# Start of the attention phase: earlier row statistics and earlier loading of transposed x, with moved SBUF buffers and reordered block normalisation

A Trainium2 kernel in raw Bass, reviewed for correctness before it was run.

## The reference

~~~python
import numpy as np
import jax
import jax.numpy as jnp
def _softmax(x, axis=-1):
    return jax.nn.softmax(x, axis=axis)
def _gelu(x):
    return jax.nn.gelu(x, approximate=True)
def _silu(x):
    return jax.nn.silu(x)
def _sigmoid(x):
    return jax.nn.sigmoid(x)
def _layernorm(x, axis=-1, eps=1e-05):
    m = jnp.mean(x, axis=axis, keepdims=True)
    v = jnp.var(x, axis=axis, keepdims=True)
    return (x - m) / jnp.sqrt(v + eps)
def _scatter_add(tgt, idx, src, axis=0):
    return tgt.at[idx].add(src)
def _segment_sum(src, seg, n):
    return jax.ops.segment_sum(src, seg, n)
kernel_name = 'mk_sandwich_d1_jaxref_r4_050e3d'
def setup_inputs(seed: int=0):
    np.random.seed(seed)
    _w = jnp.asarray
    def _L0_attn_setup():
        import jax, jax.numpy as jnp
        import numpy as np
        H = 1024
        D = H // 4
        key = jax.random.key(seed)
        k1, k2, k3, k4, k5 = jax.random.split(key, 5)
        x = jax.random.normal(k1, (4, 1024, H), dtype=jnp.float32)
        s_in = 1.0 / np.sqrt(H)
        Wqkv = jax.random.normal(k2, (H, 3 * D), dtype=jnp.float32) * s_in
        bqkv = jax.random.normal(k3, (3 * D,), dtype=jnp.float32) * 0.01
        Wo = jax.random.normal(k4, (D, H), dtype=jnp.float32) * (1.0 / np.sqrt(D))
        bo = jax.random.normal(k5, (H,), dtype=jnp.float32) * 0.01
        return {'x': x, 'Wqkv': Wqkv, 'bqkv': bqkv, 'Wo': Wo, 'bo': bo}
    _L0_attn_in = _L0_attn_setup()
    def _L0_ffn_setup():
        import jax, jax.numpy as jnp
        import numpy as np
        D = 1024
        F = 2752
        B, S = (4, 512)
        key = jax.random.key(seed)
        k_x, k_g, k_u, k_d = jax.random.split(key, 4)
        scale = 0.02
        return {'x': jax.random.normal(k_x, (B, S, D), dtype=jnp.float32), 'W_gate': jax.random.normal(k_g, (F, D), dtype=jnp.float32) * scale, 'W_up': jax.random.normal(k_u, (F, D), dtype=jnp.float32) * scale, 'W_down': jax.random.normal(k_d, (D, F), dtype=jnp.float32) * scale}
    _L0_ffn_in = _L0_ffn_setup()
    _d = {'L0_attn_x': _L0_attn_in['x'], 'L0_attn_Wqkv': _L0_attn_in['Wqkv'], 'L0_attn_bqkv': _L0_attn_in['bqkv'], 'L0_attn_Wo': _L0_attn_in['Wo'], 'L0_attn_bo': _L0_attn_in['bo'], 'L0_ffn_W_gate': _L0_ffn_in['W_gate'], 'L0_ffn_W_up': _L0_ffn_in['W_up'], 'L0_ffn_W_down': _L0_ffn_in['W_down']}
    _x0 = _d['L0_attn_x']
    _d['L0_attn_x'] = jax.random.normal(jax.random.fold_in(jax.random.key(seed), 1), (1, 2048, 1024), dtype=_x0.dtype)
    del _x0
    return _d
def reference(L0_attn_x, L0_attn_Wqkv, L0_attn_bqkv, L0_attn_Wo, L0_attn_bo, L0_ffn_W_gate, L0_ffn_W_up, L0_ffn_W_down):
    def _L0_attn_ref(x, Wqkv, bqkv, Wo, bo):
        import jax, jax.numpy as jnp
        import numpy as np
        H = 1024
        D = H // 4
        B, S, C = x.shape
        d = C // 4
        qkv = jnp.einsum('bsc,cf->bsf', x, Wqkv) + bqkv
        qkv = qkv.reshape(B, S, 3, d)
        q, k, v = (qkv[:, :, 0], qkv[:, :, 1], qkv[:, :, 2])
        scale = 1.0 / jnp.sqrt(jnp.float32(d)).astype(x.dtype)
        attn = jnp.einsum('bqd,bkd->bqk', q, k) * scale
        attn = jax.nn.softmax(attn, axis=-1)
        out = jnp.einsum('bqk,bkd->bqd', attn, v)
        return jnp.einsum('bqd,dc->bqc', out, Wo) + bo
    def _L0_ffn_ref(x, W_gate, W_up, W_down):
        import jax, jax.numpy as jnp
        import numpy as np
        D = 1024
        F = 2752
        B, S = (4, 512)
        out_shape = x.shape[:-1] + (W_down.shape[0],)
        xt = x.reshape(-1, x.shape[-1])
        up = xt @ W_up.T
        gate = jax.nn.silu(xt @ W_gate.T)
        y = gate * up @ W_down.T
        return y.reshape(out_shape)
    x = L0_attn_x
    x = x + _layernorm(_L0_attn_ref(_layernorm(x, axis=-1), L0_attn_Wqkv, L0_attn_bqkv, L0_attn_Wo, L0_attn_bo), axis=-1)
    x = x + _layernorm(_L0_ffn_ref(_layernorm(x, axis=-1), L0_ffn_W_gate, L0_ffn_W_up, L0_ffn_W_down), axis=-1)
    return x
_drawn_inputs = setup_inputs
def setup_inputs(seed=0):
    import zlib
    import numpy as np
    out = dict(_drawn_inputs(seed))
    spreads = {}
    factors = {}
    for name, (base, spread) in spreads.items():
        noise = np.random.default_rng([zlib.crc32(name.encode()), seed]).standard_normal(out[name].shape)
        drawn = base * np.exp(spread * noise) if base else spread * noise
        out[name] = jnp.asarray(drawn.astype(out[name].dtype))
    for name, factor in factors.items():
        out[name] = (out[name] * factor).astype(out[name].dtype)
    return out
~~~

## The kernel before

This version passed the check below.

Parts that the change does not touch are left out, as marked.

~~~python
import concourse.bass as bass
from concourse import mybir
F32 = mybir.dt.float32
F32R = mybir.dt.float32r
ACT = mybir.ActivationFunctionType
ALU = mybir.AluOpType
AX = mybir.AxisListType
P = 128
S = 2048
C = 1024
D = 256
F = 2752
EPS = 1e-5
BANK = 512
KC = C // P
KD = D // P
WT = 3 * KD
TILES = S // P
BLOCK = 512
TPB = BLOCK // P
BLOCKS = S // BLOCK
FULL = F // P
REST = F - FULL * P
HALF = C // BANK
ITEM = 2048
CPI = ITEM // BANK
DOWN = (FULL - 1) // CPI
UPS = FULL + 1
ITEMS = UPS + HALF * (DOWN + 1)
HIGH, LOW = 0, 1
assert 2 * REST == P and FULL == CPI * DOWN + 1 and ITEMS % 2 == 0
def transformer_block(nc, x, xt, wqkv, bqk, bv, wo, bo, wffn, out):
    KB = 1024
    base = -(-nc.sbuf_base // 64) * 64
    def at(name, kb, shape, dt=F32):
        return nc.alloc_sbuf_tensor_at(name, [P] + shape, dt, offset=base + int(kb * KB))
    q_t = at("q_t", 0, [KD, S])
    k_t = at("k_t", 16, [KD, 2, S], F32R)
    v = at("v", 48, [TILES, 2, D], F32R)
    xn_t = at("xn_t", 80, [2, KC, BLOCK], F32R)
    wqkv_raw = at("wqkv_raw", 112, [WT, KC, P])
    xt_f32 = at("xt_f32", 112, [KC, BLOCK])
    norm_rows = at("norm_rows", 128, [2, BLOCK])
    x_tile = at("x_tile", 136, [TPB, C])
    v_half = at("v_half", 152, [D])
    v_sum = at("v_sum", 153, [2, D])
    bv_sb = at("bv_sb", 155, [D])
    wqk = at("wqk", 156, [2, KC, 2 * D], F32R)
    wv = at("wv", 188, [KC, 2, D], F32R)
    probs_t = at("probs_t", 80, [2, TILES, P], F32R)
    x1_tile = at("x1_tile", 96, [C])
    x_res = at("x_res", 100, [C])
    bo_sb = at("bo_sb", 104, [C])
    wo_sb = at("wo_sb", 112, [2, KD, C], F32R)
    wo_raw = at("wo_raw", 128, [KD, C])
    probs = at("probs", 136, [S])
    q_tile = at("q_tile", 144, [2, KD, P], F32R)
    o_half = at("o_half", 146, [D])
    o_sum = at("o_sum", 147, [D])
    o_t = at("o_t", 108, [2, KD, P], F32R)
    t_tile = at("t_tile", 0, [TPB, C])
    x1n_t = at("x1n_t", 16, [2, KC, BLOCK], F32R)
    y_tile = at("y_tile", 48, [TPB, C])
    h_t = at("h_t", 64, [FULL, 2, BLOCK], F32R)
    h_rest = at("h_rest", 64 + 4 * FULL, [BLOCK], F32R)
    silu_sb = at("silu_sb", 150, [2, BLOCK])
    h_f32 = at("h_f32", 154, [BLOCK])
    w_raw = at("w_raw", 156, [2, ITEM])
    w_sb = at("w_sb", 172, [2, 2, ITEM], F32R)
    ident = at("ident", 204, [P])
    small = [204.5]
    def tiny(name, shape):
# ... lines 73 to 77 left out
        return t
    bqk_sb = tiny("bqk_sb", [2 * KD])
    minus_half = tiny("minus_half", [1])
    eps = tiny("eps", [1])
# ... lines 82 to 87 left out
    ps = nc.alloc_psum_tensor("ps", [P, 8, BANK], F32)
    x1_dram = nc.dram_tensor("x1_dram", [S, C], F32)
    stats_dram = nc.dram_tensor("stats_dram", [BLOCKS, 2, BLOCK], F32)
    sem = nc.alloc_semaphore
    class Norm:
        def __init__(self, name, places):
            self.places = places
            self.stats = tiny(name + "_stats", [places, 2, 6])
            self.moments = tiny(name + "_moments", [2, places])
            self.var_eps = tiny(name + "_var_eps", [places])
            self.rstd = tiny(name + "_rstd", [places])
            self.stats_done = sem(name + "_stats_done")
            self.moments_done = sem(name + "_moments_done")
            self.eps_added = sem(name + "_eps_added")
            self.rstd_done = sem(name + "_rstd_done")
    norm_x = Norm("norm_x", TPB)
    norm_a = Norm("norm_a", 1)
    norm_t = Norm("norm_t", TPB)
    norm_y = Norm("norm_y", TPB)
    ident_cleared, ident_ready, scalars_set = sem("ident_cleared"), sem("ident_ready"), sem("scalars_set")
    bqk_loaded, bv_loaded, bo_loaded = sem("bqk_loaded"), sem("bv_loaded"), sem("bo_loaded")
    wqkv_loaded = [sem(f"wqkv_loaded{m}") for m in range(WT)]
    wqkv_high, wqkv_low = sem("wqkv_high"), sem("wqkv_low")
    wo_loaded, wo_high, wo_low = sem("wo_loaded"), sem("wo_high"), sem("wo_low")
    x_loaded = [sem(f"x_loaded{i}") for i in range(TPB)]
    xn_done, xt_ready, xt_high, xt_low = sem("xn_done"), sem("xt_ready"), sem("xt_high"), sem("xt_low")
    rows_loaded, xt_loaded = sem("rows_loaded"), sem("xt_loaded")
    stats_stored, norm_rows_loaded = sem("stats_stored"), sem("norm_rows_loaded")
    xt_centred, xt_normed, v_halfway = sem("xt_centred"), sem("xt_normed"), sem("v_halfway")
    qk_ready, q_copied, k_high, k_low = sem("qk_ready"), sem("q_copied"), sem("k_high"), sem("k_low")
    v_ready, v_halved, v_summed = sem("v_ready"), sem("v_halved"), sem("v_summed")
# ... lines 119 to 123 left out
    pv_ready, o_halved, o_ready = sem("pv_ready"), sem("o_halved"), sem("o_ready")
    ot_ready, ot_high, ot_low = sem("ot_ready"), sem("ot_high"), sem("ot_low")
    a_ready, a_copied, a_normed = sem("a_ready"), sem("a_copied"), sem("a_normed")
    x_res_loaded, x1_ready = sem("x_res_loaded"), sem("x1_ready")
    stored = sem("stored")
    w_loaded = [sem("w_loaded0"), sem("w_loaded1")]
    w_high, w_low, item_used = sem("w_high"), sem("w_low"), sem("item_used")
    t_loaded = [sem(f"t_loaded{i}") for i in range(TPB)]
    r_loaded = sem("r_loaded")
    x1n_done, x1t_ready = sem("x1n_done"), sem("x1t_ready")
    x1t_high, x1t_low = sem("x1t_high"), sem("x1t_low")
    gate_ready, silu_done, prod_done = sem("gate_ready"), sem("silu_done"), sem("prod_done")
    h_high, h_low, rest_split = sem("h_high"), sem("h_low"), sem("rest_split")
    y_ready, y_copied, y_normed, y_added = sem("y_ready"), sem("y_copied"), sem("y_normed"), sem("y_added")
    def cols(i, width=P):
        return bass.ds(i * width, width) if type(i) is not int else slice(i * width, (i + 1) * width)
    def three(pe, dst, stat, mov, first, last):
        pe.matmul(dst, stat(HIGH), mov(HIGH), start=first, stop=False)
        pe.matmul(dst, stat(HIGH), mov(LOW), start=False, stop=False)
        return pe.matmul(dst, stat(LOW), mov(HIGH), start=False, stop=last)
    SHORT = UPS + DOWN
    half_items = (0, SHORT, SHORT + 1)
    with nc.Block() as block:
        @block.sync
        def _(sp):
            for i in range(TPB):
                sp.dma_start(x_tile[:, i, :], x[i * P:(i + 1) * P, :]).then_inc(x_loaded[i], 16)
            for m in range(WT):
                sp.dma_start(wqkv_raw[:, m, :, :], wqkv[m]).then_inc(wqkv_loaded[m], 16)
            sp.dma_start(bqk_sb[:], bqk[:, :]).then_inc(bqk_loaded, 16)
            sp.dma_start(bv_sb[:], bv[:, :]).then_inc(bv_loaded, 16)
            def load_rows(b):
                rows = x[bass.ds(b * BLOCK, BLOCK), :].rearrange("(p i) c -> p i c", i=TPB)
                sp.dma_start(x_tile[:], rows).then_inc(rows_loaded, 16)
            def load_block(b, more):
                sp.wait_ge(xt_low, b * (2 * TPB))
                sp.dma_start(xt_f32[:], xt[b]).then_inc(xt_loaded, 16)
                sp.wait_ge(norm_x.rstd_done, b * TPB + TPB)
                for part, stat in ((0, norm_x.moments[:, 0, :]), (1, norm_x.rstd[:, :])):
                    sp.dma_start(stats_dram[b, part, :].rearrange("(p i) -> p i", i=TPB),
                                 stat).then_inc(stats_stored, 16)
                sp.wait_ge(stats_stored, b * 32)
                sp.dma_start(norm_rows[:], stats_dram[b].partition_broadcast(P)).then_inc(norm_rows_loaded, 16)
                if more:
                    load_rows(b + 1)
            sp.wait_ge(xt_ready, 2 * TPB)
            load_rows(1)
            sp.wait_ge(wqkv_low, WT)
            with sp.Fori(1, BLOCKS - 1) as b:
                load_block(b, True)
            load_block(BLOCKS - 1, False)
            sp.wait_ge(xt_normed, KC * (BLOCKS - 1))
            sp.dma_start(wo_raw[:], wo[:, :, :]).then_inc(wo_loaded, 16)
            sp.wait_ge(v_low, TILES)
            sp.dma_start(bo_sb[:], bo[:, :]).then_inc(bo_loaded, 16)
            def load_item(s, slot):
                if type(s) is int and s in half_items:
                    sp.dma_start(w_raw[:, slot, 0:ITEM // 2], wffn[s, :, 0:ITEM // 2]).then_inc(w_loaded[slot], 16)
                else:
                    sp.dma_start(w_raw[:, slot, :], wffn[s, :, :]).then_inc(w_loaded[slot], 16)
            def load_residual(t):
                sp.dma_start(x_res[:], x[bass.ds(t * P, P), :]).then_inc(x_res_loaded, 16)
            def store_x1(t):
                sp.wait_ge(x1_ready, t + 1)
                sp.dma_start(x1_dram[bass.ds(t * P, P), :], x1_tile[:]).then_inc(stored, 16)
            def next_residual(t):
                sp.wait_ge(stored, t * 16 + 16)
                load_residual(t + 1)
            load_residual(0)
            load_item(0, 0)
            load_item(1, 1)
            with sp.Fori(0, TILES - TPB) as t:
                store_x1(t)
                next_residual(t)
            def load_t(b, i):
                sp.dma_start(t_tile[:, i, :], x1_dram[bass.ds(b * BLOCK + i * P, P), :]).then_inc(t_loaded[i], 16)
            def load_r(b, i):
                sp.dma_start(t_tile[:, i, :], x1_dram[bass.ds(b * BLOCK + i * P, P), :]).then_inc(r_loaded, 16)
            def tick(b, s, slot):
                sp.wait_ge(w_low, b * (2 * ITEMS) + s * 2 + 2)
# ... lines 204 to 207 left out
            for i in range(TPB):
                load_t(0, i)
            with sp.Fori(TILES - TPB, TILES - 1) as t:
                store_x1(t)
                next_residual(t)
            store_x1(TILES - 1)
            sp.wait_ge(stored, 16 * TILES)
            def up(b, post):
# ... lines 216 to 221 left out
                if post is not None:
                    with sp.Fori(0, TPB) as i:
                        tick(b, i * 2 + 2, 0)
                        tick(b, i * 2 + 3, 1)
                        sp.wait_ge(y_added, post * TPB + i + 1)
                        sp.dma_start(out[bass.ds(post * BLOCK + i * P, P), :], y_tile[:, i, :]).then_inc(stored, 16)
                with sp.Fori(0 if post is None else TPB, FULL // 2) as p:
                    tick(b, p * 2 + 2, 0)
                    tick(b, p * 2 + 3, 1)
            def down(b, more):
                if more:
                    sp.wait_ge(x1t_ready, b * (2 * TPB) + 2 * TPB)
                    for i in range(TPB):
                        load_t(b + 1, i)
                else:
                    for i in range(TPB):
                        load_r(b, i)
                for s in range(UPS, ITEMS if more else ITEMS - 2):
                    tick(b, s, s % 2)
            up(0, None)
            with sp.Fori(0, BLOCKS - 1) as b:
                down(b, True)
                up(b + 1, b)
            down(BLOCKS - 1, False)
            row = (BLOCKS - 1) * BLOCK
            for i in range(TPB - 1):
                sp.wait_ge(y_added, (BLOCKS - 1) * TPB + i + 1)
# ... lines 249 to 254 left out
        def _(pool):
# ... lines 256 to 262 left out
            def rstd(norm, n, i):
                pool.wait_ge(norm.moments_done, n + 1)
                pool.tensor_tensor(norm.var_eps[:, i:i + 1], norm.moments[:, 1, i:i + 1], eps[:],
                                   ALU.add).then_inc(norm.eps_added, 1)
                pool.wait_ge(norm.eps_added, n + 1)
# ... lines 268 to 273 left out
            def sum_y(b, i):
                pool.wait_ge(r_loaded, b * (16 * TPB) + 16 * TPB)
                pool.wait_ge(y_normed, b * TPB + i + 1)
                pool.tensor_tensor(y_tile[:, i, :], y_tile[:, i, :], t_tile[:, i, :], ALU.add).then_inc(y_added, 1)
            with pool.Fori(0, BLOCKS) as b:
                for i in range(TPB):
                    rstd(norm_x, b * TPB + i, i)
            with pool.Fori(0, TILES - 3) as t:
                rstd(norm_a, t, 0)
                sum_x1(t)
# ... lines 284 to 292 left out
            def outputs(b):
                with pool.Fori(0, TPB) as i:
                    rstd(norm_y, b * TPB + i, 0)
                    sum_y(b, i)
            with pool.Fori(0, BLOCKS - 1) as b:
                for i in range(TPB):
                    rstd(norm_t, b * TPB + (TPB + i), i)
# ... lines 300 to 305 left out
        def _(act):
            def split_wqkv(m):
                act.wait_ge(wqkv_loaded[m], 16)
                if m < 2 * KD:
                    dst = wqk[:, HIGH, :, cols(m)]
                else:
                    dst = wv[:, :, HIGH, cols(m - 2 * KD)]
                act.copy(dst, wqkv_raw[:, m, :, :]).then_inc(wqkv_high, 1)
            def xt_group(n, i, g):
                act.wait_ge(xt_ready, n * 2 + (g + 1))
                act.copy(xn_t[:, HIGH, 4 * g:4 * g + 4, cols(i)],
                         ps[:, 6 + g, :].rearrange("p (k t) -> p k t", k=4)).then_inc(xt_high, 1)
            def xt_piece(n, i, g):
                if g == 0:
                    act.wait_ge(v_halfway, n + 1)
                else:
                    act.wait_ge(v_ready, n + 1)
                act.copy(xn_t[:, HIGH, 4 * g:4 * g + 4, cols(i)],
                         xt_f32[:, 4 * g:4 * g + 4, cols(i)]).then_inc(xt_high, 1)
            def qk_out(b):
                for m in range(2 * KD):
                    act.wait_ge(qk_ready, b * (2 * KD) + (m + 1))
                    d = m % KD
                    if m < KD:
                        act.activation(q_t[:, d, cols(b, BLOCK)], ps[:, m, :], ACT.Identity,
                                       bias=bqk_sb[:, m:m + 1]).then_inc(q_copied, 1)
                    else:
                        act.activation(k_t[:, d, HIGH, cols(b, BLOCK)], ps[:, m, :], ACT.Identity,
                                       bias=bqk_sb[:, m:m + 1]).then_inc(k_high, 1)
            def v_out(n, i):
                act.wait_ge(v_summed, n + 1)
                act.copy(v[:, n, HIGH, :], v_sum[:, i % 2, :]).then_inc(v_high, 1)
            for i in range(TPB):
                xt_group(i, i, 0)
                xt_group(i, i, 1)
                if i == 1:
                    split_wqkv(0)
            for m in range(1, WT):
                split_wqkv(m)
            act.wait_ge(bqk_loaded, 16)
            with act.Fori(0, BLOCKS - 1) as b:
                qk_out(b)
                act.wait_ge(xt_normed, b * KC + KC)
                for i in range(TPB):
                    xt_piece(b * TPB + i, i, 0)
                    if i > 0:
                        v_out(b * TPB + (i - 1), i - 1)
                    xt_piece(b * TPB + i, i, 1)
                v_out(b * TPB + (TPB - 1), TPB - 1)
            act.wait_ge(wo_loaded, 16)
            act.wait_ge(xt_low, 2 * TILES)
            act.copy(wo_sb[:, HIGH, :, :], wo_raw[:]).then_inc(wo_high, 1)
            qk_out(BLOCKS - 1)
            def q_split(t):
                if type(t) is not int or t > 0:
                    act.wait_ge(s_ready, t * 4)
                else:
                    act.wait_ge(q_copied, KD * BLOCKS)
                act.copy(q_tile[:, HIGH, :, :], q_t[:, :, cols(t)]).then_inc(q_high, 1)
            def split_item_high(b, s, slot, pair=None):
                whole = not (type(s) is int and s in half_items)
                pair = s // 2 if pair is None else pair
                act.wait_ge(w_loaded[slot], b * (16 * ITEMS // 2) + pair * 16 + 16)
                n = ITEM // 2
                if whole:
                    for p in (0, 1):
                        act.copy(w_sb[:, slot, HIGH, p * n:(p + 1) * n], w_raw[:, slot, p * n:(p + 1) * n]).then_inc(w_high, 1)
                else:
# ... lines 374 to 381 left out
            def exponentials(t):
                act.wait_ge(max_negated, t + 1)
                for g in range(4):
                    act.activation(probs[:, cols(g, BANK)], ps[:, g, :], ACT.Exp, bias=neg_max[:],
                                   scale=float(D) ** -0.5, accum_out=bank_sum[:, g:g + 1]).then_inc(exp_done, 1)
            def o_out(t):
                act.wait_ge(sum_inverted, t + 1)
                act.wait_ge(pv_ready, t + 1)
                act.activation(o_half[:], ps[:, 6, D:2 * D], ACT.Copy, scale=inv_sum[:]).then_inc(o_halved, 1)
            def attend(t, item=None):
                inner = type(t) is not int
# ... lines 393 to 410 left out
            attend(2, 1)
            with act.Fori(3, TILES - 1) as t:
                attend(t)
            attend(TILES - 1)
# ... lines 415 to 444 left out
            def up(b, first):
# ... lines 446 to 450 left out
                silu_rest(b)
                with act.Fori(0, FULL // 2) as p:
                    tick(b, p * 2 + 2, 0, p + 1)
                    silu(b, p * 2, 1)
                    tick(b, p * 2 + 3, 1, p + 2)
                    silu(b, p * 2 + 1, 0)
            def y_out(i, half, bank):
                act.copy(y_tile[:, i, cols(half, BANK)], ps[:, bank, :]).then_inc(y_copied, 1)
            def down(b, more):
                for s in range(UPS, ITEMS):
                    if s < ITEMS - 1 or more:
                        tick(b, s, s % 2)
                    if s == UPS:
                        silu(b, FULL - 1, 1)
                    if more and UPS < s <= UPS + TPB:
                        x1t_tile(b * TPB + (s - UPS - 1 + TPB), s - UPS - 1)
                    if s == SHORT + 1:
# ... lines 468 to 470 left out
                for i in range(TPB):
# ... lines 472 to 475 left out
                    y_out(i, 1, i)
            up(0, True)
            with act.Fori(0, BLOCKS - 1) as b:
                down(b, True)
                up(b + 1, False)
            down(BLOCKS - 1, False)
        @block.vector
        def _(dve):
            def row_stats(norm, i, src):
                for h in range(HALF):
                    dve.bn_stats(norm.stats[:, i, h, :], src[:, cols(h, BANK)]).then_inc(norm.stats_done, 1)
            def stats_in(norm, n):
                dve.wait_ge(norm.stats_done, n * 2 + 2)
            def moments(norm, i):
                dve.bn_aggr(norm.moments[:, :, i], norm.stats[:, i, :, :]).then_inc(norm.moments_done, 1)
            def normed(norm, n, i, src, done):
                dve.wait_ge(norm.rstd_done, n + 1)
                dve.tensor_scalar(src, src, norm.moments[:, 0, i:i + 1], norm.rstd[:, i:i + 1],
                                  ALU.subtract, ALU.mult).then_inc(done, 1)
            def low(dst, src, high):
                return dve.tensor_tensor(dst, src, high.bitcast(F32), ALU.subtract)
            def x_stats(i):
                dve.wait_ge(x_loaded[i], 16)
                row_stats(norm_x, i, x_tile[:, i, :])
            def x_normed(n, i):
                normed(norm_x, n, i, x_tile[:, i, :], xn_done)
            def split_wqkv(m):
                dve.wait_ge(wqkv_high, m + 1)
                if m < 2 * KD:
                    low(wqk[:, LOW, :, cols(m)], wqkv_raw[:, m, :, :], wqk[:, HIGH, :, cols(m)]).then_inc(wqkv_low, 1)
                else:
                    part = cols(m - 2 * KD)
                    low(wv[:, :, LOW, part], wqkv_raw[:, m, :, :], wv[:, :, HIGH, part]).then_inc(wqkv_low, 1)
            def xt_group(n, i, g):
                dve.wait_ge(xt_high, n * 2 + (g + 1))
                k = slice(4 * g, 4 * g + 4)
                low(xn_t[:, LOW, k, cols(i)], ps[:, 6 + g, :].rearrange("p (k t) -> p k t", k=4),
                    xn_t[:, HIGH, k, cols(i)]).then_inc(xt_low, 1)
            def norm_transposed(b):
                dve.wait_ge(xt_loaded, b * 16)
                dve.wait_ge(norm_rows_loaded, b * 16)
                for k in range(KC):
                    dve.tensor_tensor(xt_f32[:, k, :], xt_f32[:, k, :], norm_rows[:, 0, :],
                                      ALU.subtract).then_inc(xt_centred, 1)
                for k in range(KC):
                    dve.wait_ge(xt_centred, b * KC + (k + 1 - KC))
                    dve.tensor_tensor(xt_f32[:, k, :], xt_f32[:, k, :], norm_rows[:, 1, :],
                                      ALU.mult).then_inc(xt_normed, 1)
            def xt_piece(n, i, g):
                dve.wait_ge(xt_high, n * 2 + (g + 1))
                k = slice(4 * g, 4 * g + 4)
                low(xn_t[:, LOW, k, cols(i)], xt_f32[:, k, cols(i)], xn_t[:, HIGH, k, cols(i)]).then_inc(xt_low, 1)
            def k_split(b):
                for d in range(KD):
                    dve.wait_ge(k_high, b * KD + (d + 1))
                    m = KD + d
                    dve.scalar_tensor_tensor(out=k_t[:, d, LOW, cols(b, BLOCK)], in0=ps[:, m, :],
                                             scalar=bqk_sb[:, m:m + 1],
                                             in1=k_t[:, d, HIGH, cols(b, BLOCK)].bitcast(F32),
                                             op0=ALU.add, op1=ALU.subtract).then_inc(k_low, 1)
            def v_add(n, i):
                dve.wait_ge(v_ready, n + 1)
                bank = ps[:, 4 + i % 2, :]
                dve.tensor_tensor(v_half[:], bank[:, D:2 * D], bv_sb[:], ALU.add).then_inc(v_halved, 1)
                dve.wait_ge(v_halved, n + 1)
                dve.tensor_tensor(v_sum[:, i % 2, :], bank[:, 0:D], v_half[:], ALU.add).then_inc(v_summed, 1)
            def v_split(n, i):
                dve.wait_ge(v_high, n + 1)
                low(v[:, n, LOW, :], v_sum[:, i % 2, :], v[:, n, HIGH, :]).then_inc(v_low, 1)
            x_stats(0)
            stats_in(norm_x, 0)
            moments(norm_x, 0)
            for i in range(1, TPB):
                x_stats(i)
                stats_in(norm_x, i)
                moments(norm_x, i)
                x_normed(i - 1, i - 1)
                if i > 1:
                    xt_group(i - 2, i - 2, 0)
                    xt_group(i - 2, i - 2, 1)
            x_normed(TPB - 1, TPB - 1)
            split_wqkv(0)
            for i in (TPB - 2, TPB - 1):
                xt_group(i, i, 0)
                xt_group(i, i, 1)
            for m in range(1, WT):
                split_wqkv(m)
            dve.wait_ge(bqk_loaded, 16)
            dve.wait_ge(bv_loaded, 16)
            def block_stats(b):
                dve.wait_ge(rows_loaded, b * 16)
                for i in range(TPB):
                    row_stats(norm_x, i, x_tile[:, i, :])
                stats_in(norm_x, b * TPB + (TPB - 1))
            def block_moments():
                for i in range(TPB):
                    moments(norm_x, i)
            def project(b, more):
                norm_transposed(b + 1)
                k_split(b)
                for i in range(TPB):
                    xt_piece(b * TPB + (TPB + i), i, 0)
                    if i > 0:
                        v_split(b * TPB + (i - 1), i - 1)
                    xt_piece(b * TPB + (TPB + i), i, 1)
                    v_add(b * TPB + i, i)
                if more:
                    block_stats(b + 2)
                v_split(b * TPB + (TPB - 1), TPB - 1)
                if more:
                    block_moments()
            block_stats(1)
            block_moments()
            with dve.Fori(0, BLOCKS - 2) as b:
                project(b, True)
            project(BLOCKS - 2, False)
            dve.wait_ge(wo_high, 1)
            low(wo_sb[:, LOW, :, :], wo_raw[:], wo_sb[:, HIGH, :, :]).then_inc(wo_low, 1)
            k_split(BLOCKS - 1)
            def q_split(t):
                dve.wait_ge(q_high, t + 1)
                low(q_tile[:, LOW, :, :], q_t[:, :, cols(t)], q_tile[:, HIGH, :, :]).then_inc(q_low, 1)
            def split_item_low(b, s, slot):
                whole = not (type(s) is int and s in half_items)
                n = ITEM // 2
                for p in ((0, 1) if whole else (0,)):
                    dve.wait_ge(w_high, b * (2 * ITEMS) + s * 2 + (p + 1))
                    part = slice(p * n, (p + 1) * n)
                    low(w_sb[:, slot, LOW, part], w_raw[:, slot, part],
                        w_sb[:, slot, HIGH, part]).then_inc(w_low, 1 if whole else 2)
            def invert_sum(t):
                dve.wait_ge(exp_done, t * 4 + 4)
                dve.reduce_sum(row_sum[:], bank_sum[:], AX.X).then_inc(sum_done, 1)
                dve.wait_ge(sum_done, t + 1)
                dve.reciprocal(inv_sum[:], row_sum[:]).then_inc(sum_inverted, 1)
            def ot_split(t):
                dve.wait_ge(ot_high, t + 1)
                low(o_t[:, LOW, :, :], ps[:, 7, 0:D].rearrange("p (k t) -> p k t", k=KD),
                    o_t[:, HIGH, :, :]).then_inc(ot_low, 1)
            def maximum(t, g):
                dve.wait_ge(s_ready, t * 4 + (g + 1))
                dve.reduce_max(bank_max[:, g:g + 1], ps[:, g, :], AX.X).then_inc(bank_maxed, 1)
                if g == 3:
# ... lines 619 to 621 left out
                    dve.tensor_scalar(neg_max[:], row_max[:], -float(D) ** -0.5, None,
                                      ALU.mult).then_inc(max_negated, 1)
            def pt_split(t, g, bank):
                dve.wait_ge(pt_high, t * 4 + (g + 1))
# ... lines 626 to 632 left out
            def a_stats(t):
                dve.wait_ge(a_copied, t * 2 + 2)
                row_stats(norm_a, 0, x1_tile)
                stats_in(norm_a, t)
            def o_out(t):
                dve.wait_ge(o_halved, t + 1)
                dve.scalar_tensor_tensor(out=o_sum[:], in0=ps[:, 6, 0:D], scalar=inv_sum[:], in1=o_half[:],
                                         op0=ALU.mult, op1=ALU.add).then_inc(o_ready, 1)
            def a_norm(t):
                normed(norm_a, t, 0, x1_tile[:], a_normed)
            def t_stats(b, i):
                dve.wait_ge(t_loaded[i], b * 16 + 16)
                row_stats(norm_t, i, t_tile[:, i, :])
            def t_normed(b, i):
                normed(norm_t, b * TPB + i, i, t_tile[:, i, :], x1n_done)
            def first_block_moments(i):
                t_stats(0, i)
                stats_in(norm_t, i)
                moments(norm_t, i)
            def attend(t, item=None):
                inner = type(t) is not int
# ... lines 654 to 661 left out
                if inner or t >= 2:
# ... lines 663 to 666 left out
                    if inner:
                        q_split(t + 1)
                    moments(norm_a, 0)
                if item is not None:
                    split_item_low(0, item, item)
# ... lines 672 to 679 left out
            q_split(0)
            v_add(first, 0)
            v_split(first, 0)
            for g in range(4):
                maximum(0, g)
            q_split(1)
            for i in range(1, TPB):
                v_add(first + i, i)
                v_split(first + i, i)
            attend(1, 0)
            dve.wait_ge(bo_loaded, 16)
            attend(2, 1)
            with dve.Fori(3, TILES - 1) as t:
                attend(t)
            attend(last)
# ... lines 695 to 700 left out
            def t_stats_in(b, i):
                stats_in(norm_t, b * TPB + i)
            def t_pair(b, i):
                t_stats(b, i)
                t_stats_in(b, i)
                t_stats(b, i + 1)
                moments(norm_t, i)
                t_normed(b, i)
            def t_second(b, i):
                moments(norm_t, i)
                t_normed(b, i)
            invert_sum(last)
# ... lines 713 to 731 left out
            a_stats(last - 1)
            moments(norm_a, 0)
            a_norm(last - 1)
            def tick(b, s, slot):
# ... lines 736 to 739 left out
            def hidden(b, c, slot):
                dve.wait_ge(h_low, b * UPS + c + 1)
                dve.wait_ge(silu_done, b * UPS + c + 2)
                dve.wait_ge(item_used, b * ITEMS + c + 2)
                dve.tensor_tensor(h_f32[:], silu_sb[:, slot, :], ps[:, 2 * slot + 1, :], ALU.mult).then_inc(prod_done, 1)
                dve.wait_ge(prod_done, b * UPS + c + 2)
                dve.tensor_copy(h_t[:, c, HIGH, :], h_f32[:]).then_inc(h_high, 1)
                dve.wait_ge(h_high, b * UPS + c + 2)
                low(h_t[:, c, LOW, :], h_f32[:], h_t[:, c, HIGH, :]).then_inc(h_low, 1)
            def hidden_rest(b):
                up_half = slice(REST, P)
                dve.wait_ge(silu_done, b * UPS + 1)
                dve.tensor_tensor(h_f32[up_half, :], silu_sb[up_half, 0, :], ps[up_half, 0, :],
                                  ALU.mult).then_inc(prod_done, 1)
                dve.wait_ge(prod_done, b * UPS + 1)
                dve.tensor_copy(h_rest[0:REST, :], h_f32[up_half, :])
# ... lines 756 to 758 left out
            def y_stats(b, i):
                dve.wait_ge(y_copied, b * (2 * TPB) + i + (TPB + 1))
                row_stats(norm_y, 0, y_tile[:, i, :])
            def y_norm(b, i):
                normed(norm_y, b * TPB + i, 0, y_tile[:, i, :], y_normed)
            def up(b, post):
# ... lines 765 to 787 left out
                with dve.Fori(0 if post is None else TPB, FULL // 2) as p:
# ... lines 789 to 791 left out
                    hidden(b, p * 2 + 1, 0)
            def down(b, more):
                for s in range(UPS, ITEMS):
                    if more and s in (UPS + 1, UPS + 3):
# ... lines 796 to 806 left out
                    if not more and s == ITEMS - 2:
                        dve.wait_ge(y_copied, b * (2 * TPB) + TPB)
                        for i in range(TPB):
                            dve.bn_stats(norm_y.stats[:, i, 0, :], y_tile[:, i, 0:BANK]).then_inc(norm_y.stats_done, 1)
            up(0, None)
            with dve.Fori(0, BLOCKS - 1) as b:
# ... lines 813 to 816 left out
            def last_moments(i):
                dve.wait_ge(y_copied, b * (2 * TPB) + TPB + i + 1)
                dve.bn_stats(norm_y.stats[:, i, 1, :], y_tile[:, i, BANK:C]).then_inc(norm_y.stats_done, 1)
                dve.wait_ge(norm_y.stats_done, b * (2 * TPB) + TPB + i + 1)
                moments(norm_y, i)
            def last_normed(i, part):
                dve.wait_ge(norm_y.rstd_done, b * TPB + i + 1)
                dve.tensor_scalar(y_tile[:, i, part], y_tile[:, i, part], norm_y.moments[:, 0, i:i + 1],
                                  norm_y.rstd[:, i:i + 1], ALU.subtract, ALU.mult).then_inc(y_normed, 1)
            def last_sum(i, part, done):
                dve.wait_ge(y_normed, b * TPB + done)
# ... lines 828 to 842 left out
        def _(pe):
# ... lines 844 to 848 left out
            def xt_group(i, g):
                if g == 0:
                    pe.wait_ge(xn_done, i + 1)
                if i > 0:
                    pe.wait_ge(xt_low, i * 2 + (g - 1))
                transposes(6 + g, 4 * g, x_tile[:, i, :], 4).then_inc(xt_ready, 1)
            def qk(b):
                for m in range(2 * KD):
                    pe.wait_ge(wqkv_low, m + 1)
                    for k in range(KC):
                        if m == 0 and k % 4 == 0:
                            pe.wait_ge(xt_low, b * (2 * TPB) + (2 * TPB - 1 + k // 4))
                        last = three(pe, ps[:, m, :], lambda p: wqk[:, p, k, cols(m)], lambda p: xn_t[:, p, k, :],
                                     k == 0, k == KC - 1)
                    last.then_inc(qk_ready, 1)
            def project_v(n, i):
# ... lines 865 to 867 left out
                elif i == 1:
                    pe.wait_ge(xt_centred, (n - 1) * (KC // TPB) + 1)
                for k in range(KC):
                    pe.matmul(bank, xn_t[:, HIGH, k, cols(i)], wv[:, k, :, :], start=k == 0, stop=False)
# ... lines 872 to 879 left out
            with pe.Fori(0, BLOCKS - 1) as b:
                qk(b)
                pe.wait_ge(wqkv_low, WT)
                for i in range(TPB):
                    project_v(b * TPB + i, i)
# ... lines 885 to 960 left out
            def up(b, post):
# ... lines 962 to 989 left out
                with pe.Fori(0, FULL // 2) as p:
                    gate_up(p * 2 + 1, 0, True)
                    gate_up(p * 2 + 2, 1, True)
            def down(b, more):
                def add_chunk(bank, i, c, w, first):
                    return three(pe, ps[:, bank, :], lambda p: h_t[:, c, p, cols(i)], w, first, False)
# ... lines 996 to 1036 left out
def kernel(**inputs):
# ... lines 1038 to 1072 left out
    args = [nc.dram_tensor(name, value.shape, mybir.dt.from_np(value.dtype), kind="ExternalInput").ap()
            for name, value in arrays.items()]
    args.append(nc.dram_tensor("out", (S, C), F32, kind="ExternalOutput").ap())
# ... lines 1076 to 1079 left out
~~~

## The change

The change takes load latency out of the QKV projection's start. `wqkv_raw` moves under `v`, which frees `xt_f32` to be loaded without waiting for the weight split. A new buffer `rows_first`, placed under `q_t`, receives block 1's rows early, so their statistics can be taken between the weight splits. In each later block the next block's statistics run first in `project`. The sync queue exchanges the statistics, prefetches the next rows, and then loads the next transposed block.

~~~diff
--- before.py
+++ after.py
@@ -37,9 +37,10 @@
     q_t = at("q_t", 0, [KD, S])
     k_t = at("k_t", 16, [KD, 2, S], F32R)
     v = at("v", 48, [TILES, 2, D], F32R)
     xn_t = at("xn_t", 80, [2, KC, BLOCK], F32R)
-    wqkv_raw = at("wqkv_raw", 112, [WT, KC, P])
+    rows_first = at("rows_first", 0, [TPB, C])
+    wqkv_raw = at("wqkv_raw", 48, [WT, KC, P])
     xt_f32 = at("xt_f32", 112, [KC, BLOCK])
     norm_rows = at("norm_rows", 128, [2, BLOCK])
     x_tile = at("x_tile", 136, [TPB, C])
     v_half = at("v_half", 152, [D])
@@ -147,32 +148,41 @@
         @block.sync
         def _(sp):
             for i in range(TPB):
                 sp.dma_start(x_tile[:, i, :], x[i * P:(i + 1) * P, :]).then_inc(x_loaded[i], 16)
-            for m in range(WT):
+            def load_rows(b, dst):
+                rows = x[b * BLOCK:(b + 1) * BLOCK, :].rearrange("(p i) c -> p i c", i=TPB)
+                sp.dma_start(dst[:], rows).then_inc(rows_loaded, 16)
+            def load_wqkv(m):
                 sp.dma_start(wqkv_raw[:, m, :, :], wqkv[m]).then_inc(wqkv_loaded[m], 16)
-            sp.dma_start(bqk_sb[:], bqk[:, :]).then_inc(bqk_loaded, 16)
-            sp.dma_start(bv_sb[:], bv[:, :]).then_inc(bv_loaded, 16)
-            def load_rows(b):
-                rows = x[bass.ds(b * BLOCK, BLOCK), :].rearrange("(p i) c -> p i c", i=TPB)
-                sp.dma_start(x_tile[:], rows).then_inc(rows_loaded, 16)
-            def load_block(b, more):
-                sp.wait_ge(xt_low, b * (2 * TPB))
-                sp.dma_start(xt_f32[:], xt[b]).then_inc(xt_loaded, 16)
+            def exchange_stats(b):
                 sp.wait_ge(norm_x.rstd_done, b * TPB + TPB)
                 for part, stat in ((0, norm_x.moments[:, 0, :]), (1, norm_x.rstd[:, :])):
                     sp.dma_start(stats_dram[b, part, :].rearrange("(p i) -> p i", i=TPB),
                                  stat).then_inc(stats_stored, 16)
                 sp.wait_ge(stats_stored, b * 32)
+                if b > 1:
+                    sp.wait_ge(xt_normed, (b - 1) * KC)
                 sp.dma_start(norm_rows[:], stats_dram[b].partition_broadcast(P)).then_inc(norm_rows_loaded, 16)
-                if more:
-                    load_rows(b + 1)
+            def load_transposed(b):
+                sp.dma_start(xt_f32[:], xt[b]).then_inc(xt_loaded, 16)
+            load_wqkv(0)
+            load_wqkv(1)
+            load_rows(1, rows_first)
+            sp.dma_start(bqk_sb[:], bqk[:, :]).then_inc(bqk_loaded, 16)
+            sp.dma_start(bv_sb[:], bv[:, :]).then_inc(bv_loaded, 16)
+            for m in range(2, WT):
+                load_wqkv(m)
+            load_transposed(1)
             sp.wait_ge(xt_ready, 2 * TPB)
-            load_rows(1)
-            sp.wait_ge(wqkv_low, WT)
-            with sp.Fori(1, BLOCKS - 1) as b:
-                load_block(b, True)
-            load_block(BLOCKS - 1, False)
+            load_rows(2, x_tile)
+            exchange_stats(1)
+            for b in range(2, BLOCKS):
+                exchange_stats(b)
+                if b < BLOCKS - 1:
+                    load_rows(b + 1, x_tile)
+                sp.wait_ge(xt_low, b * (2 * TPB))
+                load_transposed(b)
             sp.wait_ge(xt_normed, KC * (BLOCKS - 1))
             sp.dma_start(wo_raw[:], wo[:, :, :]).then_inc(wo_loaded, 16)
             sp.wait_ge(v_low, TILES)
             sp.dma_start(bo_sb[:], bo[:, :]).then_inc(bo_loaded, 16)
@@ -342,8 +352,9 @@
                     split_wqkv(0)
             for m in range(1, WT):
                 split_wqkv(m)
             act.wait_ge(bqk_loaded, 16)
+            act.wait_ge(norm_x.stats_done, 2 * 2 * TPB)
             with act.Fori(0, BLOCKS - 1) as b:
                 qk_out(b)
                 act.wait_ge(xt_normed, b * KC + KC)
                 for i in range(TPB):
@@ -510,18 +521,15 @@
                 dve.wait_ge(xt_high, n * 2 + (g + 1))
                 k = slice(4 * g, 4 * g + 4)
                 low(xn_t[:, LOW, k, cols(i)], ps[:, 6 + g, :].rearrange("p (k t) -> p k t", k=4),
                     xn_t[:, HIGH, k, cols(i)]).then_inc(xt_low, 1)
-            def norm_transposed(b):
-                dve.wait_ge(xt_loaded, b * 16)
-                dve.wait_ge(norm_rows_loaded, b * 16)
-                for k in range(KC):
-                    dve.tensor_tensor(xt_f32[:, k, :], xt_f32[:, k, :], norm_rows[:, 0, :],
-                                      ALU.subtract).then_inc(xt_centred, 1)
-                for k in range(KC):
-                    dve.wait_ge(xt_centred, b * KC + (k + 1 - KC))
-                    dve.tensor_tensor(xt_f32[:, k, :], xt_f32[:, k, :], norm_rows[:, 1, :],
-                                      ALU.mult).then_inc(xt_normed, 1)
+            def centre(b, k):
+                dve.tensor_tensor(xt_f32[:, k, :], xt_f32[:, k, :], norm_rows[:, 0, :],
+                                  ALU.subtract).then_inc(xt_centred, 1)
+            def scale(b, k):
+                dve.wait_ge(xt_centred, b * KC + (k + 1 - KC))
+                dve.tensor_tensor(xt_f32[:, k, :], xt_f32[:, k, :], norm_rows[:, 1, :],
+                                  ALU.mult).then_inc(xt_normed, 1)
             def xt_piece(n, i, g):
                 dve.wait_ge(xt_high, n * 2 + (g + 1))
                 k = slice(4 * g, 4 * g + 4)
                 low(xn_t[:, LOW, k, cols(i)], xt_f32[:, k, cols(i)], xn_t[:, HIGH, k, cols(i)]).then_inc(xt_low, 1)
@@ -541,8 +549,36 @@
                 dve.tensor_tensor(v_sum[:, i % 2, :], bank[:, 0:D], v_half[:], ALU.add).then_inc(v_summed, 1)
             def v_split(n, i):
                 dve.wait_ge(v_high, n + 1)
                 low(v[:, n, LOW, :], v_sum[:, i % 2, :], v[:, n, HIGH, :]).then_inc(v_low, 1)
+            def block_stats(b, rows):
+                dve.wait_ge(rows_loaded, b * 16)
+                for i in range(TPB):
+                    row_stats(norm_x, i, rows[:, i, :])
+                stats_in(norm_x, b * TPB + (TPB - 1))
+            def block_moments():
+                for i in range(TPB):
+                    moments(norm_x, i)
+            def project(b, more):
+                if more:
+                    block_stats(b + 2, x_tile)
+                dve.wait_ge(xt_loaded, b * 16 + 16)
+                dve.wait_ge(norm_rows_loaded, b * 16 + 16)
+                centre(b + 1, 0)
+                if more:
+                    block_moments()
+                for k in range(1, KC):
+                    centre(b + 1, k)
+                for k in range(KC):
+                    scale(b + 1, k)
+                k_split(b)
+                for i in range(TPB):
+                    xt_piece(b * TPB + (TPB + i), i, 0)
+                    if i > 0:
+                        v_split(b * TPB + (i - 1), i - 1)
+                    xt_piece(b * TPB + (TPB + i), i, 1)
+                    v_add(b * TPB + i, i)
+                v_split(b * TPB + (TPB - 1), TPB - 1)
             x_stats(0)
             stats_in(norm_x, 0)
             moments(norm_x, 0)
             for i in range(1, TPB):
@@ -557,36 +593,15 @@
             split_wqkv(0)
             for i in (TPB - 2, TPB - 1):
                 xt_group(i, i, 0)
                 xt_group(i, i, 1)
-            for m in range(1, WT):
+            split_wqkv(1)
+            block_stats(1, rows_first)
+            block_moments()
+            for m in range(2, WT):
                 split_wqkv(m)
             dve.wait_ge(bqk_loaded, 16)
             dve.wait_ge(bv_loaded, 16)
-            def block_stats(b):
-                dve.wait_ge(rows_loaded, b * 16)
-                for i in range(TPB):
-                    row_stats(norm_x, i, x_tile[:, i, :])
-                stats_in(norm_x, b * TPB + (TPB - 1))
-            def block_moments():
-                for i in range(TPB):
-                    moments(norm_x, i)
-            def project(b, more):
-                norm_transposed(b + 1)
-                k_split(b)
-                for i in range(TPB):
-                    xt_piece(b * TPB + (TPB + i), i, 0)
-                    if i > 0:
-                        v_split(b * TPB + (i - 1), i - 1)
-                    xt_piece(b * TPB + (TPB + i), i, 1)
-                    v_add(b * TPB + i, i)
-                if more:
-                    block_stats(b + 2)
-                v_split(b * TPB + (TPB - 1), TPB - 1)
-                if more:
-                    block_moments()
-            block_stats(1)
-            block_moments()
             with dve.Fori(0, BLOCKS - 2) as b:
                 project(b, True)
             project(BLOCKS - 2, False)
             dve.wait_ge(wo_high, 1)
~~~

## The check

The check is the build for the chip, then a run in the instruction-level simulator with its race detector on. The run must end, and the outputs must be finite and agree with the reference within bounds. The ways it can end:

A. it passes
B. a data race: two accesses to the same memory (SBUF, PSUM or DRAM) that nothing orders, a PSUM bank conflict among them
C. a semaphore race: a wait that different increments can meet, or an increment or clear that is not ordered with a wait and can change what the wait sees
D. deadlock or hang: instructions wait on each other for ever, whether the build finds the cycle, the simulator stops, or the run times out
E. NaN or inf turns up in an output or on the way
F. wrong values: finite, but they differ from the reference by more than the check allows
G. a read of memory that was never written or still holds another tile's data, or an access out of bounds
H. the build refuses the kernel: no space, an operand or instruction that the hardware rules do not allow, or a check of the builder such as low-precision accumulation
I. the chip stops the program with an error

## The review, before the run

**Least trusted: `rows_loaded`.** `load_rows(1, rows_first)` and `load_rows(2, x_tile)` both add 16 to it. Between them the sync engine waits only on `sp.wait_ge(xt_ready, 2 * TPB)`.

- `xt_ready` reaches 8 when PE has transposed the four tiles of block 0. That needs `xn_done` = 4 and `xt_low` ≥ 6. The vector engine supplies both before `split_wqkv(1)`, and so before `block_stats(1, rows_first)`.
- Nothing on that path waits for `rows_loaded`, so both row DMAs may be in flight when the vector engine executes `dve.wait_ge(rows_loaded, b * 16)` with b = 1.
- The value 16 can then come from block 2's load, or from a mixture of engine completions. The Trainium skill's DMA page says that completion is not FIFO per issuing engine and asks for one semaphore per in-flight slot.
- `bn_stats` on `rows_first` is therefore not ordered after the DMA that fills it. The new `act.wait_ge(norm_x.stats_done, 2 * 2 * TPB)` guards `q_t` over the same bytes.
- The old code issued block 2's rows after `rstd_done` ≥ 8, which follows the vector engine's wait at 16.
- Elsewhere the kernel keeps this rule. `x_loaded[i]`, `wqkv_loaded[m]` and `t_loaded[i]` are separate where waits are separate. `r_loaded` and `stats_stored` are shared only where the wait covers every DMA.
- `load_rows(3)` is safe: it follows `exchange_stats(2)`, so `rstd_done` ≥ 12, so the wait at 32.

**Second doubt: `norm_x.stats`.** `block_moments()` for block 1 reads it, and `block_stats(2)` in `project(0)` rewrites it. No wait between them covers `moments_done` = 8. This is write-after-read on one in-order engine and probably accepted if the detector credits program order there. However, `hidden` does wait on `h_low` for the same kind of reuse of `h_f32`.

**Checked and found safe:**
- `rows_first` (0–16 KB) under `q_t`: `stats_done` gains 8 per block, so 16 is the end of block 1's reads. The wait stands before the first `qk_out`.
- `wqkv_raw` (48–72 KB) under `v`: PE waits `wqkv_low` ≥ 6 before `project_v`. Then `v_ready`, `v_summed` and `v_high` lead to the writes of `v`.
- `xt_f32` (112–128 KB): nothing else lives there at the start. Later loads wait for `xt_low` ≥ 16 and 24. `xt_loaded` therefore has one DMA outstanding, and the waits are 16, 32 and 48.
- `norm_rows`: overwritten only after `xt_normed` ≥ 8 and 16, when the scaling that reads it is finished.
- `norm_x.moments` and `rstd`: `block_moments()` for block b+2 follows the wait `norm_rows_loaded` ≥ 16(b+1). That load was issued after the stores that read them had completed.
- `stats_stored`: two increments of 16 per exchange, with waits at 32, 64 and 96.
- `x_tile`: reloaded for block 2 after all eight transpose groups, and for block 3 after `rstd_done` ≥ 12.
- `xt_centred`: still 8 per block. `scale(b + 1, k)` waits for 8b + k + 1, and PE's wait of 8b + 1 is met by `centre(b + 1, 0)`.
- Deadlock: act finishes every `split_wqkv` before its new wait. Project 0 needs rows 32, `xt_loaded` 16 and `norm_rows_loaded` 16, none of which depends on it. Project 1 needs `exchange_stats(2)`, which needs only project 0's moments and scaling. Project 2 follows the same pattern.
- Layout: rows are still `(p i)` on both sides of `stats_dram`, and the arithmetic is unchanged.
- Build: the sync loop now uses Python integers, and no new operand kind appears.

If the detector treated DMAs of one queue as finishing in order, the first doubt would close and the version would probably pass. The kernel's own use of semaphores suggests that it does not.

Chances: A 0.16, B 0.12, C 0.66, D 0.01, E 0.005, F 0.015, G 0.015, H 0.01, I 0.005.

Forecast: C.

## The result

The version failed with a semaphore race.

~~~text
SemaphoreRace: DVE (I-1445) waits for semaphore $141 rows_loaded >= 16, which can be met by SP (I-118) (incremented it to 16) and also by SP (I-127) (incremented it to 32): on hardware the wait may pass after either.
~~~

## The repair

A later version passed the same check. Against the failing version:

~~~diff
--- before.py
+++ after.py
@@ -106,19 +106,19 @@
     norm_t = Norm("norm_t", TPB)
     norm_y = Norm("norm_y", TPB)
     ident_cleared, ident_ready, scalars_set = sem("ident_cleared"), sem("ident_ready"), sem("scalars_set")
     bqk_loaded, bv_loaded, bo_loaded = sem("bqk_loaded"), sem("bv_loaded"), sem("bo_loaded")
     wqkv_loaded = [sem(f"wqkv_loaded{m}") for m in range(WT)]
     wqkv_high, wqkv_low = sem("wqkv_high"), sem("wqkv_low")
     wo_loaded, wo_high, wo_low = sem("wo_loaded"), sem("wo_high"), sem("wo_low")
     x_loaded = [sem(f"x_loaded{i}") for i in range(TPB)]
     xn_done, xt_ready, xt_high, xt_low = sem("xn_done"), sem("xt_ready"), sem("xt_high"), sem("xt_low")
-    rows_loaded, xt_loaded = sem("rows_loaded"), sem("xt_loaded")
+    rows_first_loaded, rows_loaded, xt_loaded = sem("rows_first_loaded"), sem("rows_loaded"), sem("xt_loaded")
     stats_stored, norm_rows_loaded = sem("stats_stored"), sem("norm_rows_loaded")
     xt_centred, xt_normed, v_halfway = sem("xt_centred"), sem("xt_normed"), sem("v_halfway")
     qk_ready, q_copied, k_high, k_low = sem("qk_ready"), sem("q_copied"), sem("k_high"), sem("k_low")
     v_ready, v_halved, v_summed = sem("v_ready"), sem("v_halved"), sem("v_summed")
     v_high, v_low = sem("v_high"), sem("v_low")
     q_high, q_low, s_ready = sem("q_high"), sem("q_low"), sem("s_ready")
     bank_maxed, row_maxed, max_negated = sem("bank_maxed"), sem("row_maxed"), sem("max_negated")
     exp_done, sum_done, sum_inverted = sem("exp_done"), sem("sum_done"), sem("sum_inverted")
     pt_ready, pt_high, pt_low = sem("pt_ready"), sem("pt_high"), sem("pt_low")
@@ -143,49 +143,49 @@
         pe.matmul(dst, stat(HIGH), mov(LOW), start=False, stop=False)
         return pe.matmul(dst, stat(LOW), mov(HIGH), start=False, stop=last)
     SHORT = UPS + DOWN
     half_items = (0, SHORT, SHORT + 1)
     with nc.Block() as block:
         @block.sync
         def _(sp):
             for i in range(TPB):
                 sp.dma_start(x_tile[:, i, :], x[i * P:(i + 1) * P, :]).then_inc(x_loaded[i], 16)
-            def load_rows(b, dst):
+            def load_rows(b, dst, loaded):
                 rows = x[b * BLOCK:(b + 1) * BLOCK, :].rearrange("(p i) c -> p i c", i=TPB)
-                sp.dma_start(dst[:], rows).then_inc(rows_loaded, 16)
+                sp.dma_start(dst[:], rows).then_inc(loaded, 16)
             def load_wqkv(m):
                 sp.dma_start(wqkv_raw[:, m, :, :], wqkv[m]).then_inc(wqkv_loaded[m], 16)
             def exchange_stats(b):
                 sp.wait_ge(norm_x.rstd_done, b * TPB + TPB)
                 for part, stat in ((0, norm_x.moments[:, 0, :]), (1, norm_x.rstd[:, :])):
                     sp.dma_start(stats_dram[b, part, :].rearrange("(p i) -> p i", i=TPB),
                                  stat).then_inc(stats_stored, 16)
                 sp.wait_ge(stats_stored, b * 32)
                 if b > 1:
                     sp.wait_ge(xt_normed, (b - 1) * KC)
                 sp.dma_start(norm_rows[:], stats_dram[b].partition_broadcast(P)).then_inc(norm_rows_loaded, 16)
             def load_transposed(b):
                 sp.dma_start(xt_f32[:], xt[b]).then_inc(xt_loaded, 16)
             load_wqkv(0)
             load_wqkv(1)
-            load_rows(1, rows_first)
+            load_rows(1, rows_first, rows_first_loaded)
             sp.dma_start(bqk_sb[:], bqk[:, :]).then_inc(bqk_loaded, 16)
             sp.dma_start(bv_sb[:], bv[:, :]).then_inc(bv_loaded, 16)
             for m in range(2, WT):
                 load_wqkv(m)
             load_transposed(1)
             sp.wait_ge(xt_ready, 2 * TPB)
-            load_rows(2, x_tile)
+            load_rows(2, x_tile, rows_loaded)
             exchange_stats(1)
             for b in range(2, BLOCKS):
                 exchange_stats(b)
                 if b < BLOCKS - 1:
-                    load_rows(b + 1, x_tile)
+                    load_rows(b + 1, x_tile, rows_loaded)
                 sp.wait_ge(xt_low, b * (2 * TPB))
                 load_transposed(b)
             sp.wait_ge(xt_normed, KC * (BLOCKS - 1))
             sp.dma_start(wo_raw[:], wo[:, :, :]).then_inc(wo_loaded, 16)
             sp.wait_ge(v_low, TILES)
             sp.dma_start(bo_sb[:], bo[:, :]).then_inc(bo_loaded, 16)
             def load_item(s, slot):
                 if type(s) is int and s in half_items:
                     sp.dma_start(w_raw[:, slot, 0:ITEM // 2], wffn[s, :, 0:ITEM // 2]).then_inc(w_loaded[slot], 16)
@@ -545,27 +545,28 @@
                 dve.wait_ge(v_ready, n + 1)
                 bank = ps[:, 4 + i % 2, :]
                 dve.tensor_tensor(v_half[:], bank[:, D:2 * D], bv_sb[:], ALU.add).then_inc(v_halved, 1)
                 dve.wait_ge(v_halved, n + 1)
                 dve.tensor_tensor(v_sum[:, i % 2, :], bank[:, 0:D], v_half[:], ALU.add).then_inc(v_summed, 1)
             def v_split(n, i):
                 dve.wait_ge(v_high, n + 1)
                 low(v[:, n, LOW, :], v_sum[:, i % 2, :], v[:, n, HIGH, :]).then_inc(v_low, 1)
             def block_stats(b, rows):
-                dve.wait_ge(rows_loaded, b * 16)
                 for i in range(TPB):
                     row_stats(norm_x, i, rows[:, i, :])
                 stats_in(norm_x, b * TPB + (TPB - 1))
             def block_moments():
                 for i in range(TPB):
                     moments(norm_x, i)
             def project(b, more):
                 if more:
+                    dve.wait_ge(rows_loaded, b * 16 + 16)
+                    dve.wait_ge(norm_x.moments_done, b * TPB + 2 * TPB)
                     block_stats(b + 2, x_tile)
                 dve.wait_ge(xt_loaded, b * 16 + 16)
                 dve.wait_ge(norm_rows_loaded, b * 16 + 16)
                 centre(b + 1, 0)
                 if more:
                     block_moments()
                 for k in range(1, KC):
                     centre(b + 1, k)
                 for k in range(KC):
@@ -589,18 +590,19 @@
                 if i > 1:
                     xt_group(i - 2, i - 2, 0)
                     xt_group(i - 2, i - 2, 1)
             x_normed(TPB - 1, TPB - 1)
             split_wqkv(0)
             for i in (TPB - 2, TPB - 1):
                 xt_group(i, i, 0)
                 xt_group(i, i, 1)
             split_wqkv(1)
+            dve.wait_ge(rows_first_loaded, 16)
             block_stats(1, rows_first)
             block_moments()
             for m in range(2, WT):
                 split_wqkv(m)
             dve.wait_ge(bqk_loaded, 16)
             dve.wait_ge(bv_loaded, 16)
             with dve.Fori(0, BLOCKS - 2) as b:
                 project(b, True)
             project(BLOCKS - 2, False)
~~~

## Which parts matter

Each of these was run through the same check:

- only the part of the repair at lines 115 to 115 (from `rows_loaded, xt_loaded = sem("rows_loaded"), sem("xt_loaded")`) of the failing version: failed with a semaphore race, as before
- only the part of the repair at lines 554 to 554 (from `dve.wait_ge(rows_loaded, b * 16)`) of the failing version: failed with a data race ("RaceCondition: Single-core race (core 0) / READ(rows_first_53) without proper synchronization with prior op WRITE(rows_first_53) that updates rows_loaded to 16, but this READ only waited on rows_loaded >= 0. The prior op is SDMA packets on HWDGE queue of SP (qSPDynamicHW) engines 0,1,2,3,4,5,6,7,8,9,10,11,12,13,14,15 (#6 on engine 0). / Prior Instruction I-118 :  SP DMACopy out=[dt.float32@rows_first_53_set:[[4096, 128], [1, 4096]]] in=[dt.float32@x_set+524288:[[4096, 128], [1, 4096]]] queue=qSPDynamicHW mode=Copy oob_is_err=True cce_op=AluOpType.bypass ")
- the repair without its part at lines 554 to 554 (from `dve.wait_ge(rows_loaded, b * 16)`) of the failing version: deadlocked ("DeadlockException: Deadlock detected! / simulate(): machine quiescent with 47 timeline(s) still parked — deadlock: /   core 0 I-134: parked on SemWait { wait: SyncWait { sync_type: semaphore, id: 103, ant_name: Some("norm_x_rstd_done"), wait_mode: sem_ge_imm, wait_value: Some(12), wait_reg: None }, receive_overhead_ns: 0 }")
- the repair without its part at lines 563 to 598 (from `block_stats(b + 2, x_tile)`) of the failing version: failed with a data race ("RaceCondition: Single-core race (core 0) / READ(rows_first_53) without proper synchronization with prior op WRITE(rows_first_53) that updates rows_first_loaded to 16, but this READ only waited on rows_first_loaded >= 0. The prior op is SDMA packets on HWDGE queue of SP (qSPDynamicHW) engines 0,1,2,3,4,5,6,7,8,9,10,11,12,13,14,15 (#6 on engine 0). / Prior Instruction I-118 :  SP DMACopy out=[dt.float32@rows_first_53_set:[[4096, 128], [1, 4096]]] in=[dt.float32@x_set+524288:[[4096, 128], [1, 4096]]] queue=qSPDynamicHW mode=Copy oob_is_err=True cce_op=AluOp")

## Why

**The fault.** Two DMAs add to one semaphore with no wait between them that depends on the first having been consumed. `load_rows(1, rows_first)` and `load_rows(2, x_tile)` both end in `.then_inc(rows_loaded, 16)`. Between them the sync engine executes only one wait, `sp.wait_ge(xt_ready, 2 * TPB)`, which is a count of 8 from PE's transposes. That wait says nothing about the first row load or about the vector engine having seen it.

The vector engine's first use is `dve.wait_ge(rows_loaded, b * 16)` in `block_stats(1, rows_first)`, a wait for 16. In code order it comes after `xt_group(3, 3, 1)`, which needs `xt_high` ≥ 8. Act raises that only after `xt_ready` ≥ 8. So whenever the vector engine reaches this wait, the condition that releases the block-2 load has already been met. Both DMAs may be in flight, and the count of 16 may contain increments from either.

This is the tool's message. I-118 is the write into `rows_first`, as the later data-race message shows, and it brings the count to 16. The increment to 32 is the next one on `rows_loaded`, which is the block-2 load.

The version before did not have this. There, block 2's rows were loaded inside `load_block(1, True)`, after `norm_x.rstd_done` ≥ 8. That needs block 1's moments, which come after the vector engine's wait at 16.

**What the repair does.** Block 1's load gets its own semaphore, `rows_first_loaded`, and the vector engine waits for 16 on it just before `block_stats(1, rows_first)`. `rows_loaded` now counts only blocks 2 and 3, and `project` waits for `b * 16 + 16`, that is 16 and 32. The load of block 3 follows `exchange_stats(2)`, so `rstd_done` ≥ 12, so the wait at 16 has passed. Each wait then has one possible meaning. This is a cure, because the read really becomes ordered after its DMA.

**The parts.**
- The declaration alone changes nothing: the same semaphore race.
- Deleting the old wait alone removes the semaphore message but leaves `rows_first` read with no wait, and a data race is reported. That would only move the complaint.
- The repair without its new waits (the part at 563 to 598) gives the same data race, now naming `rows_first_loaded`.
- The repair with the old wait kept in `block_stats` deadlocks. On the sync engine the order is `load_rows(2, …)`, `exchange_stats(1)`, `exchange_stats(2)`, then `load_rows(3, …)`. It is parked in `exchange_stats(2)` on `norm_x_rstd_done` ≥ 12. By the code, the vector engine in `project(0, True)` reaches the kept wait in `block_stats(2, …)`, which asks for 32, before `block_moments()`. The 32 needs the block-3 load, and `rstd_done` = 12 needs those moments. The tool text printed shows only the sync engine's side.

So the renumbering must go together with the new semaphore.

**Not settled.** The repair also adds `dve.wait_ge(norm_x.moments_done, b * TPB + 2 * TPB)`. It does not concern `rows_loaded`. It orders block 1's `bn_aggr` reads of `norm_x.stats` before block 2's `bn_stats` overwrite them. In the old order this followed from the wait on `norm_rows_loaded`; in the first trip of the new `project` nothing but program order covers it. No run removes this line alone, so whether the check would have refused it is not known.

## On a chip

Yes, it could do harm: early engine completions of the block-2 load can fill the count to 16 while part of `rows_first` has not landed, so block 1's means and variances could come from stale bytes. This rests on the Trainium skill's DMA page, which reports just this on trn2 for two in-flight DMAs sharing a semaphore, with a few partitions read stale. How often it would happen here is not shown; the block-2 load is issued behind several weight loads.

## The review in hindsight

The forecast was right and named the line. The deciding step was to ask what the sync engine waits on between the two loads, to find only `xt_ready`, and to compare that with the old order, where the second load followed `rstd_done` ≥ 8.

One point could have been added. The review says both DMAs "may be in flight", which is right. The vector engine's own `xt_group(3, 3, 1)` lies downstream of `xt_ready` = 8, so the condition for the second load is already met whenever the vector engine reaches its wait.

The second doubt, on `norm_x.stats`, was called "probably accepted". The repair adds a wait exactly there, but no run isolates it, so that judgement is neither confirmed nor refuted.

## What to carry to other kernels

When a load is moved earlier, list every other DMA that increments its semaphore. For each wait, ask whether the next increment can be issued before that wait has passed. If it can, give the early load its own semaphore and a wait on it before the first read of its buffer; the Trainium skill's DMA page asks for one per in-flight slot. Then renumber every remaining wait on the old semaphore: here the new semaphore with the old wait left in place deadlocked, and dropping the old wait alone turned the semaphore race into a data race.
